# A change to a kernel

A Trainium2 kernel in raw Bass. Each change is traced through the code before it is run; then its result is given, and at the end why.

## The kernel

This version passes the check below. Parts that the changes do not touch are left out, as marked.

~~~python
from contextlib import ExitStack
import concourse.bass as bass
from concourse import mybir
ALU = mybir.AluOpType
ACT = mybir.ActivationFunctionType
AX = mybir.AxisListType
F32 = mybir.dt.float32
BF16 = mybir.dt.bfloat16
I32 = mybir.dt.int32
U32 = mybir.dt.uint32
ds = bass.ds
P = 128
N = 3125
NB = -(-N // P)
NP = NB * P
LAST = N - (NB - 1) * P
D = 256
DH = D // 2
E = 50000
J = -(-E // P)
J += -J % 4
TAIL = E - (P - 1) * J
G = 4
GE = G * P
U = 6
NG = (E + NB * (GE - 1)) // GE
T = NG * G
SPARE = T * P
# ... lines 29 to 32 left out
LN_EPS = 1e-5
# ... lines 34 to 45 left out
EXPERTS = 64
# ... lines 47 to 53 left out
def tagged(nc, name):
    return f"{name}_{nc.next_id()}"
class Shared:
    pass
class Semaphores:
    def __init__(self, nc):
        self.nc, self.held = nc, []
# ... lines 61 to 69 left out
class Chain:
    def __init__(self, eng, sem, base=0):
        self.eng, self.sem, self.base, self.n = eng, sem, base, 0
    def mark(self, ins):
        self.n += 1
        ins.then_inc(self.sem, 1)
        return ins
    def done(self, ins):
        self.mark(ins)
        self.eng.wait_ge(self.sem, self.base + self.n)
# ... lines 80 to 109 left out
class Numbers:
    def __init__(self, nc, eng, table, name, top=NB - 1, ring=U):
        self.eng, self.table, self.top, self.ring = eng, table, top, ring
        self.regs = [eng.alloc_register(tagged(nc, f"{name}{n}_")) for n in range(2 * ring)]
    def load(self, i):
        self.eng.load(self.regs, self.table[:, ds(i * self.ring, 2 * self.ring)])
# ... lines 116 to 120 left out
def rows(dram):
    return dram.rearrange("(b p) c -> p b c", p=P)
def b3(ap, n):
    return ap.unsqueeze(2).to_broadcast([ap.shape[0], ap.shape[1], n])
def mid(ap, n):
    return ap.unsqueeze(1).to_broadcast([ap.shape[0], n, ap.shape[1]])
def load_inputs(nc, k, a):
    with Semaphores(nc) as sem, ExitStack() as ctx:
        s_clear = sem("s_clear")
        s_iota = sem("s_iota")
# ... lines 131 to 145 stand in the diff
                nc.vector.memset(padrec[:, :, 3:4], SPARE).then_inc(s_pad, 1)
                nc.vector.memset(k.ones[:, :], 1.0)
                nc.vector.memset(k.zero[:, :], 0.0)
                dve.wait_ge(s_iota, 2)
                nc.vector.tensor_scalar(k.ident[:, :], k.iota[:, :], pcol[:, 0:1], None, ALU.is_equal).then_inc(s_const, 1)
                nc.vector.tensor_scalar(k.identb[:, :], k.iota[:, :], pcol[:, 0:1], None, ALU.is_equal).then_inc(s_const, 1)
                nc.vector.tensor_scalar(k.tri[:, :], k.iota[:, :], pcol[:, 0:1], None, ALU.is_gt).then_inc(s_const, 1)
            @block.gpsimd
            def _(pool):
                nc.gpsimd.iota(k.iota[:, :], [[1, P]], base=0, channel_multiplier=0,
                               allow_small_or_imprecise_dtypes=True).then_inc(s_iota, 1)
                nc.gpsimd.iota(pcol[:, :], [[0, 1]], base=0, channel_multiplier=1,
# ... lines 158 to 175 stand in the diff
        sb = lambda n, s, d: ctx.enter_context(nc.sbuf_tensor(tagged(nc, n), s, d))
        s_chain = sem("s_chain")
        s_cnt = sem("s_cnt")
        s_tot = sem("s_tot")
        s_gb = sem("s_gb")
        s_gbd = sem("s_gbd")
        blk_i = sb("blk_i", [P, 2, J], I32)
        blk = sb("blk", [P, 2, J], F32)
        loc_i = sb("loc_i", [P, 2, J], I32)
        loc = sb("loc", [P, 2, J], F32)
        mask = sb("mask", [P, NK, 2, J], BF16)
        cnt = sb("cnt", [P, NK, 2], F32)
        bnum = sb("bnum", [P, NK], F32)
        scan = sb("scan", [P, 2, J], F32)
        pos = sb("pos", [P, 2, J], F32)
        onesj = sb("onesj", [P, J], F32)
        gi = sb("gi", [P, 2, NK], I32)
        gf = sb("gf", [P, 2, NK], F32)
        gend = sb("gend", [P, 2, NK], F32)
        offs = sb("offs", [P, 2, NK], F32)
        gb_f = sb("gb_f", [P, 2], F32)
        gb_i = sb("gb_i", [P, 2], I32)
# ... lines 198 to 204 stand in the diff
        with nc.Block() as block:
            @block.gpsimd
            def _(pool):
                nc.gpsimd.iota(bnum[:, :], [[1, NK]], base=0, channel_multiplier=0,
                               allow_small_or_imprecise_dtypes=True).then_inc(s_cnt, 1)
            @block.vector
            def _(dve):
                c = Chain(dve, s_chain)
# ... lines 213 to 221 left out
                with dve.Fori(0, NK) as b:
# ... lines 223 to 226 left out
                nc.vector.tensor_reduce(cnt[:, :, :], mask[:, :, :, :], AX.X, ALU.add).then_inc(s_cnt, 1)
# ... lines 228 to 262 left out
                c.done(nc.vector.tensor_scalar(pos[:, :, :], pos_i[:, :, :], float(T), None, ALU.mult))
                c.done(nc.vector.tensor_tensor(pos[:, :, :], pos[:, :, :], tile_i[:, :, :], ALU.add))
                c.done(nc.vector.scalar_tensor_tensor(out=pos[:, :, :], in0=mask[:, NB, :, :], scalar=float(SPARE),
                                                      in1=pos[:, :, :], op0=ALU.mult, op1=ALU.add))
                for n, col in ((0, 4), (1, 3)):
                    c.mark(nc.vector.tensor_scalar(R[:, :, col], pos[:, n, :], float(SPARE), None, ALU.min))
                c.mark(nc.vector.tensor_scalar(R[:, :, 0], k.keys[:, 1, :], float(NP - 1), None, ALU.min))
                c.mark(nc.vector.tensor_copy(R[:, :, 2].bitcast(F32), k.wts[:, :]))
                c.mark(nc.vector.tensor_copy(R[:, :, 1].bitcast(F32), loc[:, 0, :]))
                dve.wait_ge(s_chain, c.n)
            @block.tensor
            def _(pe):
                pe.wait_ge(s_cnt, NK + 2)
                c2 = cnt[:, :, :].rearrange("p b k -> p (b k)")
                nc.tensor.matmul(pref[:, :], k.tri[:, :], c2, start=True, stop=True)
                nc.tensor.matmul(tot[:, :], k.ones[:, 0:P], c2, start=True, stop=True).then_inc(s_tot, 1)
            @block.sync
            def _(sp):
                sp.wait_ge(s_gb, 1)
                for n in range(2):
                    sp.dma_start(k.gb_d[n, :, :], gb_i[:, n:n + 1]).then_inc(s_gbd, 16)
                sp.wait_ge(s_gbd, 32)
# ... lines 285 to 306 stand in the diff
                zeros = k.acc[:, :, :].rearrange("p b c -> p (b c)")
                fwd = k.fwd_d.rearrange("(p t) c -> p (t c)", p=P)
                chunk = T * W_FWD // FILLS
                for n in range(FILLS):
                    sp.dma_start(fwd[:, n * chunk:(n + 1) * chunk], zeros[:, 0:chunk]).then_inc(s_zeroed, 16)
                for t in range(0, MT, NB):
# ... lines 313 to 368 stand in the diff
        q = k.sems
        nth = lambda t: turn * NG + t
        use = lambda i, j: turn * uses(j) + i
        rec = sb("rec", [P, U, G, 4], I32)
        hs = sb("hs", [P, U, G, width], F32)
# ... lines 374 to 376 left out
        with nc.Block() as block:
            @block.sync
            def _(sp):
                def step(i, j):
                    t = i * U + j
                    if not (isinstance(i, int) and i == 0):
                        sp.wait_ge(q.gather[j], use(i, j) * (16 * G))
                        sp.sem_inc(q.gate_sp, 1)
                        sp.wait_ge(q.oh, nth(t - U + 1))
                        sp.sem_inc(q.gate_sp, 1)
                    sp.dma_start(rec[:, j, :, :], k.rec_d[:, ds(t * G, G), :]).then_inc(q.rec[j], 16)
                pipeline(sp, step, 0)
            @block.gpsimd
            def _(pool):
                def step(i, j):
# ... lines 392 to 395 left out
                    pool.sem_inc(q.gate_pool, 1)
                    for g in range(G):
                        nc.gpsimd.indirect_dma_start(
                            out=hs[:, j, g, :], out_offset=None, in_=table,
                            in_offset=bass.IndirectOffsetOnAxis(ap=rec[:, j, g, 0:1], axis=0)).then_inc(q.gather[j], 16)
                pipeline(pool, step, 0)
            @block.vector
            def _(dve):
# ... lines 404 to 406 left out
                def step(i, j):
                    if now := lagged(i, j, 0):
# ... lines 409 to 412 left out
                        nc.vector.tensor_tensor(oh[:, j % 2, :, :], mid(k.iota[:, :], G),
                                                b3(recf[:, j, :, 1], P), ALU.is_equal).then_inc(q.oh, 1)
# ... lines 415 to 435 left out
def send_messages(nc, k):
    with Semaphores(nc) as sem, ExitStack() as ctx:
        sb = lambda n, s, d=F32: ctx.enter_context(nc.sbuf_tensor(tagged(nc, n), s, d))
# ... lines 439 to 447 left out
        s_sent = [sem(f"s_sent{j}") for j in range(U)]
# ... lines 449 to 457 left out
        with nc.Block() as block:
            @block.sync
            def _(sp):
                def step(i, j):
                    t = i * U + j
                    if not (isinstance(i, int) and i == 0):
                        sp.wait_ge(s_sent[j], i * (16 * G))
                        sp.sem_inc(s_gate_sp, 1)
                    sp.dma_start(rec[:, j, :, :], k.rec_d[:, ds(t * G, G), :]).then_inc(s_rec[j], 16)
                pipeline(sp, step, 0)
            @block.gpsimd
            def _(pool):
                def step(i, j):
                    t = i * U + j
                    pool.wait_ge(s_msg, t + 1)
                    pool.sem_inc(s_gate_pool, 1)
                    for g in range(G):
                        nc.gpsimd.indirect_dma_start(
                            out=k.fwd_d, out_offset=bass.IndirectOffsetOnAxis(ap=rec[:, j, g, 3:4], axis=0),
                            in_=msg[:, j, g, :], in_offset=None, bounds_check=SPARE - 1,
                                oob_is_err=False).then_inc(s_sent[j], 16)
                pipeline(pool, step, 0)
                for j in range(U):
                    pool.wait_ge(s_sent[j], uses(j) * (16 * G))
            @block.vector
            def _(dve):
# ... lines 484 to 486 left out
                def step(i, j):
                    if now := lagged(i, j, 0):
# ... lines 489 to 492 left out
                        V.tensor_tensor(oh[:, j, :, :], mid(k.iota[:, :], G), b3(recf[:, j, :, 1], P), ALU.is_equal).then_inc(s_oh, 1)
                    if last := lagged(i, j, 1):
                        i1, j1, t = last
                        V.tensor_scalar(loc[:, j1 % 2, :], rec[:, j1, :, 0], P - 1, None, ALU.bitwise_and).then_inc(s_loc, 1)
                        if not (isinstance(t, int) and t < U):
                            dve.wait_ge(s_sent[j1], i1 * (16 * G))
# ... lines 499 to 501 left out
                        V.tensor_tensor(msg[:, j1, :, 0:DH], psM[:, j1 % 2, :].rearrange("p (g c) -> p g c", g=G),
                                        b3(recf[:, j1, :, 2], DH), ALU.mult).then_inc(s_msg, 1)
                pipeline(dve, step, 1)
            @block.scalar
            def _(act):
                def step(i, j):
                    t = i * U + j
                    act.wait_ge(s_turned, t + 1)
                    if not (isinstance(i, int) and i == 0):
                        act.wait_ge(s_got, t - U + 1)
                    nc.scalar.activation(ohT[:, j, :, :].rearrange("p g e -> p (g e)"), psT[:, j % 2, :], ACT.Copy).then_inc(s_ohT, 1)
                pipeline(act, step, 0)
# ... lines 514 to 536 left out
def receive_messages(nc, k, accF):
    with Semaphores(nc) as sem, ExitStack() as ctx:
        sb = lambda n, s, d=F32: ctx.enter_context(nc.sbuf_tensor(tagged(nc, n), s, d))
        cols = DH + 1
        q = k.sems
# ... lines 542 to 552 left out
        s_clear = sem("s_clear")
# ... lines 554 to 557 left out
        with nc.Block() as block:
            @block.sync
            def _(sp):
                def step(i, j):
                    t = i * U + j
                    if not (isinstance(i, int) and i == 0):
                        sp.wait_ge(q.gather[j], i * (16 * G))
                        sp.sem_inc(q.gate_sp, 1)
                        sp.wait_ge(s_msg, t - U + 1)
                        sp.sem_inc(q.gate_sp, 1)
                    sp.dma_start(rec[:, j, :, :], k.rec_d[:, ds(t * G, G), :]).then_inc(q.rec[j], 16)
                    if not (isinstance(i, int) and i == 0):
                        sp.wait_ge(s_vF, t - U + 1)
                        sp.sem_inc(q.gate_sp, 1)
                    sp.dma_start(fw[:, j, :, :], fwd[:, ds(t * G, G), :]).then_inc(s_fw[j], 16)
                pipeline(sp, step, 0)
            @block.gpsimd
            def _(pool):
                def step(i, j):
# ... lines 577 to 580 left out
                    pool.sem_inc(q.gate_pool, 1)
                    for g in range(G):
                        nc.gpsimd.indirect_dma_start(
                            out=hs[:, j, g, :], out_offset=None, in_=k.tab_bwd,
                            in_offset=bass.IndirectOffsetOnAxis(ap=rec[:, j, g, 0:1], axis=0)).then_inc(q.gather[j], 16)
                pipeline(pool, step, 0)
            @block.vector
            def _(dve):
                V = nc.vector
                V.memset(k.acc[:, :, :], 0.0).then_inc(s_clear, 1)
                V.memset(accF[:, :, :], 0.0).then_inc(s_clear, 1)
                V.memset(msg[:, :, :, :], 1.0).then_inc(s_clear, 1)
                dve.wait_ge(s_clear, 3)
                blocks = Numbers(nc, dve, k.gb[:, 0, :], "block")
                blocksF = Numbers(nc, dve, k.gb[:, 1, :], "blockF")
                def step(i, j):
                    if now := lagged(i, j, 0):
# ... lines 598 to 609 left out
                        V.tensor_tensor(msg[:, j % 2, :, 0:DH], hs[:, j, :, :], b3(recf[:, j, :, 2], DH), ALU.mult).then_inc(s_msg, 1)
# ... lines 611 to 644 left out
def weighted_means(nc, k, a):
    send_messages(nc, k)
    with ExitStack() as ctx:
        sem = lambda n: ctx.enter_context(nc.semaphore(tagged(nc, n)))
# ... lines 649 to 652 left out
        with nc.Block() as block:
            @block.vector
            def _(dve):
                c = Chain(dve, s_deg)
                parts = ((0, k.acc, DH), (1, accF, 0))
                for key, v, _ in parts:
                    c.mark(nc.vector.tensor_scalar(k.deg[:, key, :], v[:, :, DH], 1.0, None, ALU.max))
                dve.wait_ge(s_deg, c.n)
                c.done(nc.vector.reciprocal(rdeg[:, :, :], k.deg[:, :, :]))
                for key, v, _ in parts:
                    c.mark(nc.vector.tensor_tensor(v[:, :, 0:DH], v[:, :, 0:DH], b3(rdeg[:, key, :], DH), ALU.mult))
                dve.wait_ge(s_deg, c.n)
                for key, v, lo in parts:
                    c.mark(nc.vector.tensor_tensor(k.X[:, :, lo:lo + DH], k.X[:, :, lo:lo + DH], v[:, :, 0:DH], ALU.add))
def block_steps(eng, step, lag):
    step(0)
    with eng.Fori(1, NB) as b:
# ... lines 670 to 672 left out
def paired_blocks(eng, step, lag):
    for b in range(3):
        step(b, b % 2)
    with eng.Fori(1, (NB - 1) // 2) as i:
        step(i * 2 + 1, 1)
        step(i * 2 + 2, 0)
    for b in range(NB, NB + lag):
        step(b, b % 2)
def block_before(b, lag):
    if isinstance(b, int) and not 0 <= b - lag < NB:
# ... lines 683 to 689 stand in the diff
        s_sd = sem("s_sd")
        s_rs = sem("s_rs")
        s_st = sem("s_st")
        root = sb("root", [P, 2, NB], F32)
        rs = sb("rs", [P, 2, NB], F32)
        with nc.Block() as block:
            @block.scalar
            def _(act):
                nc.scalar.activation(root[:, :, :], k.deg[:, :, :], ACT.Sqrt).then_inc(s_sd, 1)
            @block.vector
            def _(dve):
                dve.wait_ge(s_sd, 1)
                nc.vector.reciprocal(rs[:, :, :], root[:, :, :]).then_inc(s_rs, 1)
                dve.wait_ge(s_rs, 1)
                nc.vector.tensor_tensor(k.acc[:, :, 0:D], k.H[:, :, 0:D], b3(rs[:, 1, :], D), ALU.mult).then_inc(s_rs, 1)
            @block.sync
            def _(sp):
                sp.wait_ge(s_rs, 2)
                sp.dma_start(rows(k.tab_gc), k.acc[:, :, 0:D]).then_inc(s_st, 16)
                sp.wait_ge(s_st, 16)
# ... lines 710 to 737 left out
        with nc.Block() as block:
            @block.sync
            def _(sp):
                for n, w in enumerate((a["L1_gnn_W_gc"], a["L1_gnn_W_res"])):
                    sp.dma_start(W[:, n, :, :], w.rearrange("(c p) n -> p c n", p=P)).then_inc(s_w, 16)
                sp.dma_start(Wg[:, :, :], a["L1_gnn_Wg"].rearrange("(c p) n -> p c n", p=P)).then_inc(s_w, 16)
                for n, v in enumerate((a["L1_gnn_b_gc"], a["L1_gnn_b_res"])):
                    sp.dma_start(bias2[:, n, :], v.unsqueeze(0)).then_inc(s_w, 16)
                sp.dma_start(bg[:, :], a["L1_gnn_bg"].unsqueeze(0)).then_inc(s_w, 16)
            @block.vector
            def _(dve):
                dve.wait_ge(s_w, 6 * 16)
                nc.vector.tensor_tensor(bias[:, :], bias2[:, 0, :], bias2[:, 1, :], ALU.add).then_inc(s_bias, 1)
                def step(b):
                    if not (isinstance(b, int) and b == NB):
                        if not (isinstance(b, int) and b == 0):
                            dve.wait_ge(s_t1, b)
                        nc.vector.tensor_scalar(mh[:, 0, :], pick(k.acc, b, slice(0, D)).rearrange("p a c -> p (a c)"),
                                                rs[:, 0, ds(b, 1)], None, ALU.mult).then_inc(s_ms, 1)
# ... lines 757 to 767 left out
            def _(act):
                def step(b):
                    if not (isinstance(b, int) and b == NB):
                        if not (isinstance(b, int) and b == 0):
                            act.wait_ge(s_t1, b)
                            act.sem_inc(s_gate, 1)
# ... lines 774 to 784 left out
                    if not (isinstance(b, int) and b == NB):
                        act.wait_ge(s_y, b + 1)
                        act.sem_inc(s_gate, 1)
                        nc.scalar.activation(pick(k.Y, b, slice(None)).rearrange("p a c -> p (a c)"), xs[:, :],
                                             ACT.Copy).then_inc(s_yc, 1)
                s_gate = sem("s_gate")
# ... lines 791 to 827 left out
def route(nc, k, a):
    with ExitStack() as ctx:
        sb = lambda n, s, d=F32: ctx.enter_context(nc.sbuf_tensor(tagged(nc, n), s, d))
        sem = lambda n: ctx.enter_context(nc.semaphore(tagged(nc, n)))
# ... lines 832 to 865 left out
        with nc.Block() as block:
            @block.gpsimd
            def _(pool):
                nc.gpsimd.iota(enum[:, :], [[1, EXPERTS]], base=0, channel_multiplier=0,
                               allow_small_or_imprecise_dtypes=True).then_inc(s_iota, 1)
                nc.gpsimd.iota(node[:, :], [[P, NB]], base=0, channel_multiplier=1,
                               allow_small_or_imprecise_dtypes=True).then_inc(s_iota, 1)
                nc.gpsimd.iota(beyond[:, :, :], [[0, 2], [0, NB]], base=MT * P, channel_multiplier=1,
                               allow_small_or_imprecise_dtypes=True).then_inc(s_iota, 1)
            @block.vector
            def _(dve):
# ... lines 877 to 898 left out
                V.tensor_tensor(ex[:, 0, :], top[:, 1, :], top[:, 0, :], ALU.subtract).then_inc(s_exp, 1)
# ... lines 900 to 942 left out
            def _(act):
                act.wait_ge(s_exp, 1)
                nc.scalar.activation(ex[:, 1, :], ex[:, 0, :], ACT.Exp).then_inc(s_exp, 1)
            @block.tensor
            def _(pe):
                pe.wait_ge(s_exp, 1)
                for n in range(NC):
                    r = flat(cnt)[:, n * CH:(n + 1) * CH]
                    nc.tensor.matmul(pre[:, n, 0:CH], k.tri[:, :], r, start=True, stop=True)
                    mm = nc.tensor.matmul(tot[:, n, 0:CH], k.ones[:, 0:P], r, start=True, stop=True)
                mm.then_inc(s_pre, 1)
            @block.sync
            def _(sp):
                sp.wait_ge(s_et, 1)
                sp.dma_start(k.et_d, et_i[:, :]).then_inc(s_etd, 16)
                sp.wait_ge(s_etd, 16)
                sp.dma_start(k.et[:, UE:UE + P], k.et_d.rearrange("p a -> (p a)").unsqueeze(0)).then_inc(s_etd, 16)
                sp.wait_ge(s_etd, 32)
    RING = 5
    with ExitStack() as ctx:
        sb = lambda n, s, d=F32: ctx.enter_context(nc.sbuf_tensor(tagged(nc, n), s, d))
        sem = lambda n: ctx.enter_context(nc.semaphore(tagged(nc, n)))
        s_row = [sem(f"s_row{n}") for n in range(RING)]
        s_put = [sem(f"s_put{n}") for n in range(RING)]
        s_gate = sem("s_gate")
        row = sb("row", [P, RING, D])
        to = sb("to", [P, RING, 2], I32)
        with nc.Block() as block:
            @block.vector
            def _(dve):
                with dve.Fori(0, NB // RING) as i:
                    for n in range(RING):
                        b = i * RING + n
                        dve.wait_ge(s_put[n], i * 32)
                        nc.vector.tensor_copy(row[:, n:n + 1, :], pick(k.Y, b, slice(None))).then_inc(s_row[n], 1)
                        nc.vector.tensor_copy(to[:, n:n + 1, :], pick(k.slot_put, b, slice(None))).then_inc(s_row[n], 1)
            @block.gpsimd
            def _(pool):
                with pool.Fori(0, NB // RING) as i:
                    for n in range(RING):
                        pool.wait_ge(s_row[n], i * 2 + 2)
                        pool.sem_inc(s_gate, 1)
                        for m in range(TOP_K):
                            nc.gpsimd.indirect_dma_start(
                                out=k.xbuf, out_offset=bass.IndirectOffsetOnAxis(ap=to[:, n, m:m + 1], axis=0),
                                in_=row[:, n, :], in_offset=None, bounds_check=MT * P - 1,
                                oob_is_err=False).then_inc(s_put[n], 16)
                for n in range(RING):
                    pool.wait_ge(s_put[n], NB // RING * 32)
def experts(nc, k, a):
    with ExitStack() as ctx:
        sb = lambda n, s, d=F32: ctx.enter_context(nc.sbuf_tensor(tagged(nc, n), s, d))
        sem = lambda n: ctx.enter_context(nc.semaphore(tagged(nc, n)))
# ... lines 996 to 1009 left out
        s_gate = sem("s_gate")
# ... lines 1011 to 1027 left out
        with nc.Block() as block:
            @block.sync
            def _(sp):
                sp.dma_start(b1[:, :], a["L1_gnn_b1"]).then_inc(s_b1, 16)
                tiles = Numbers(nc, sp, k.et[:, :], "expert", EXPERTS - 1, UE)
                def step(i, n):
                    t = i * UE + n
                    e = tiles.at(n, 0)
                    if late(t, UE):
                        sp.wait_ge(s_h, t - UE + 1)
                        sp.sem_inc(s_gate, 1)
                    sp.dma_start(x[:, n, :], k.xbuf_t[ds(t, 1), :, :].rearrange("a p c -> (a p) c")).then_inc(s_x[n], 16)
                    sp.dma_start(w1[:, n, :, :], a["L1_gnn_w1"][ds(e, 1), :, :].rearrange("a (c p) h -> p (a c) h", p=P)).then_inc(s_w[n], 16)
                    if late(t, UE):
                        sp.wait_ge(s_y, t - UE + 1)
                        sp.sem_inc(s_gate, 1)
                    sp.dma_start(w2[:, n, :, :], a["L1_gnn_w2"][ds(e, 1), :, :].rearrange("a (c p) h -> p (a c) h", p=P)).then_inc(s_w[n], 16)
                    if late(t, UE):
                        sp.wait_ge(s_ys, t - UE + 1)
                        sp.sem_inc(s_gate, 1)
                    sp.dma_start(b2[:, n, :], a["L1_gnn_b2"][ds(e, 1), :].rearrange("a c -> (a c)").partition_broadcast(P)).then_inc(s_w[n], 16)
                pipeline(sp, step, 0, MT, tiles, UE)
            @block.gpsimd
            def _(pool):
                def step(i, n):
                    t = i * UE + n
                    pool.wait_ge(s_ys, t + 1)
                    pool.sem_inc(s_gate2, 1)
                    pool.dma_start(k.ybuf_t[ds(t, 1), :, :].rearrange("a p c -> (a p) c"), y[:, n, :]).then_inc(s_out[n], 16)
                pipeline(pool, step, 0, MT, ring=UE)
                for n in range(UE):
                    pool.wait_ge(s_out[n], MT // UE * 16)
# ... lines 1060 to 1134 left out
def combine(nc, k, a):
    RING = 5
    with ExitStack() as ctx:
        sb = lambda n, s, d=F32: ctx.enter_context(nc.sbuf_tensor(tagged(nc, n), s, d))
        sem = lambda n: ctx.enter_context(nc.semaphore(tagged(nc, n)))
# ... lines 1140 to 1142 left out
        s_gate = sem("s_gate")
# ... lines 1144 to 1151 left out
        mean = sb("mean", [P, D])
        var = sb("var", [P, D])
# ... lines 1154 to 1156 left out
        with nc.Block() as block:
            @block.sync
            def _(sp):
                for n, v in enumerate((a["L1_gnn_gamma"], a["L1_gnn_beta"])):
                    sp.dma_start(aff[:, n, :], v.partition_broadcast(P)).then_inc(s_gb, 16)
            @block.gpsimd
            def _(pool):
                with pool.Fori(0, NB // RING) as i:
                    for n in range(RING):
                        pool.wait_ge(s_from[n], i + 1)
                        pool.sem_inc(s_gate, 1)
                        for m in range(TOP_K):
                            nc.gpsimd.indirect_dma_start(
                                out=row[:, n, m, :], out_offset=None, in_=k.ybuf,
                                in_offset=bass.IndirectOffsetOnAxis(ap=frm[:, n, m:m + 1], axis=0)).then_inc(s_get[n], 16)
            @block.vector
            def _(dve):
# ... lines 1174 to 1188 left out
                c.done(V.tensor_scalar(mean[:, :], ps[:, 0, 0:D], 1.0 / N, None, ALU.mult))
                c.done(V.tensor_tensor(Yf, Yf, mid(mean[:, :], NB), ALU.subtract))
                dve.wait_ge(s_sum, 2)
                c.done(V.tensor_scalar(var[:, :], ps[:, 1, 0:D], 1.0 / N, BN_EPS, ALU.mult, ALU.add))
                dve.wait_ge(s_sd, 1)
                c.done(V.reciprocal(var[:, :], std[:, :]))
                dve.wait_ge(s_gb, 32)
                c.done(V.tensor_tensor(var[:, :], var[:, :], aff[:, 0, :], ALU.mult))
                c.done(V.tensor_tensor(Yf, Yf, mid(var[:, :], NB), ALU.mult))
                c.done(V.tensor_tensor(Yf, Yf, mid(aff[:, 1, :], NB), ALU.add))
                c.done(V.tensor_tensor(k.X[:, :, :], k.X[:, :, :], Yf, ALU.add))
            @block.scalar
            def _(act):
                act.wait_ge(s_bn, 2)
                nc.scalar.activation(k.acc[:, :, 0:D], Yf, ACT.Square).then_inc(s_sq, 1)
                act.wait_ge(s_bn, 3)
                nc.scalar.activation(std[:, :], var[:, :], ACT.Sqrt).then_inc(s_sd, 1)
            @block.tensor
            def _(pe):
                for n, (src, wait) in enumerate(((k.Y, (s_add, 2 * NB)), (k.acc, (s_sq, 1)))):
                    pe.wait_ge(*wait)
                    nc.tensor.matmul(ps[:, n, 0:D], k.ones[0:LAST, 0:P], src[0:LAST, NB - 1, 0:D], start=True, stop=False)
                    for b in range(NB - 1):
# ... lines 1212 to 1218 stand in the diff
        q = k.sems
        HN = sb("HN", [P, NB, D])
        betas = sb("betas", [P, L2_LAYERS])
        peak = sb("peak", [P, NB])
        ss = sb("ss", [P, NB])
# ... lines 1224 to 1234 left out
        rec = sb("rec", [P, U, G, 4], I32)
# ... lines 1236 to 1260 left out
            def _(sp):
                sp.dma_start(betas[:, :], a["L2_gnn_betas"].partition_broadcast(P)).then_inc(s_beta, 16)
                sp.wait_ge(s_beta, 16)
            @block.vector
            def _(dve):
                nc.vector.memset(k.H[:, :, D + 1:W_AGNN], 1.0)
        with nc.Fori(0, L2_LAYERS) as layer:
            with nc.Block() as block:
                @block.scalar
                def _(act):
                    nc.scalar.activation(HN[:, :, :], k.H[:, :, 0:D], ACT.Square).then_inc(s_sq, 1)
                    act.wait_ge(s_node, layer * 5 + 2)
                    nc.scalar.activation(rn[:, :], ss[:, :], ACT.Sqrt).then_inc(s_sq, 1)
# ... lines 1274 to 1286 left out
                def _(sp):
                    sp.wait_ge(s_node, layer * 5 + 3)
                    sp.dma_start(rows(k.tab_agnn), k.H[:, :, 0:W_AGNN]).then_inc(s_tab, 16)
                    sp.wait_ge(s_tab, layer * 16 + 16)
                    sp.sem_inc(q.gate_sp, 1)
            with nc.Block() as block:
# ... lines 1293 to 1296 left out
                def _(sp):
                    def step(i, j):
                        t = i * U + j
                        if not (isinstance(i, int) and i == 0):
                            sp.wait_ge(q.gather[j], use(i, j) * (16 * G))
                            sp.sem_inc(q.gate_sp, 1)
                            sp.wait_ge(q.oh, nth(t - U + 1))
                            sp.sem_inc(q.gate_sp, 1)
                        sp.dma_start(rec[:, j, :, :], k.rec_d[:, ds(t * G, G), :]).then_inc(q.rec[j], 16)
                    pipeline(sp, step, 0)
                @block.gpsimd
                def _(pool):
                    def step(i, j):
# ... lines 1310 to 1313 left out
                        pool.sem_inc(q.gate_pool, 1)
                        for g in range(G):
                            nc.gpsimd.indirect_dma_start(
                                out=hs[:, j, g, :], out_offset=None, in_=k.tab_agnn,
                                in_offset=bass.IndirectOffsetOnAxis(ap=rec[:, j, g, 0:1], axis=0)).then_inc(q.gather[j], 16)
                    pipeline(pool, step, 0)
                @block.vector
                def _(dve):
                    V = nc.vector
                    blocks = Numbers(nc, dve, k.gb[:, 0, :], "block")
                    def step(i, j):
# ... lines 1325 to 1335 left out
                        if old:
# ... lines 1337 to 1339 left out
                            V.tensor_tensor(tt[:, h3, :], lg[:, h3, :], psQ[:, 0:G], ALU.subtract).then_inc(q.tt, 1)
# ... lines 1341 to 1359 left out
                        if mid_:
                            dve.wait_ge(q.b, flow(t2) + 1)
                            dve.wait_ge(q.ev, flow(t2) + 1)
                            dve.sem_inc(q.gate_dve, 1)
# ... lines 1364 to 1377 left out
                        if mid_:
                            dve.wait_ge(q.m, flow(t2) + 1)
                            V.tensor_tensor(df[:, h2:h2 + 1], at, mn[:, h2:h2 + 1], ALU.subtract).then_inc(q.df, 1)
                        weighted(2, 3)
                        if mid_:
                            dve.wait_ge(q.df, flow(t2) + 1)
                            dve.sem_inc(q.gate_dve, 1)
# ... lines 1385 to 1460 left out
            with nc.Block() as block:
                @block.vector
                def _(dve):
                    c = Chain(dve, s_end, layer * 4)
                    V = nc.vector
                    c.done(V.tensor_scalar(ss[:, :], k.acc[:, :, D + 1], 1e-16, None, ALU.add))
                    c.done(V.reciprocal(rn[:, :], ss[:, :]))
                    c.done(V.tensor_tensor(HN[:, :, :], k.acc[:, :, 0:D], b3(rn[:, :], D), ALU.mult))
                    c.mark(V.tensor_scalar(k.H[:, :, 0:D], HN[:, :, :], 0.0, None, ALU.max))
        s_x = sem("s_x")
        with nc.Block() as block:
            @block.vector
            def _(dve):
# ... lines 1474 to 1480 stand in the diff
        q = k.sems
        W = sb("W", [P, L3_LAYERS, 2, W_GAT + HEADS])
        att = sb("att", [P, 2, L3_LAYERS, D])
        prod = sb("prod", [P, 2, 2, D])
# ... lines 1485 to 1487 left out
        sp_ = sb("sp", [P, NB, 2, HEADS])
        smax = sb("smax", [P, NB, HEADS])
        part = sb("part", [P, NB, HEADS])
        heads = sb("heads", [P, 1], I32)
# ... lines 1492 to 1548 left out
            def _(pool):
                nc.gpsimd.iota(node[:, :], [[P, NB]], base=0, channel_multiplier=1,
                               allow_small_or_imprecise_dtypes=True).then_inc(s_first, 1)
# ... lines 1552 to 1565 left out
        with nc.Fori(0, L3_LAYERS) as layer:
            with ExitStack() as node:
# ... lines 1568 to 1571 left out
                with nc.Block() as block:
# ... lines 1573 to 1575 left out
                    def _(dve):
                        V = nc.vector
                        V.tensor_copy(bnow[:, :], bcol[:, ds(layer, 1), :].rearrange("p a c -> p (a c)")).then_inc(s_bn, 1)
                        def step(b, slot):
                            if now := block_before(b, 0):
# ... lines 1581 to 1583 left out
                                V.tensor_tensor(xs[:, slot, :].rearrange("p (h c) -> p h c", h=HEADS),
                                                row(k.acc, b0, W_GAT).rearrange("p (h c) -> p h c", h=HEADS)[:, :, 0:C_HEAD],
                                                b3(row(den, b0, HEADS), C_HEAD), ALU.mult).then_inc(s_xs, 1)
                            if old := block_before(b, 2):
# ... lines 1588 to 1590 left out
                                V.tensor_copy(pick(sp_, b2, 0, slice(None)).rearrange("p a c -> p (a c)"),
                                              psH[:, slot, W_GAT:W_GAT + HEADS]).then_inc(s_h, 1)
# ... lines 1593 to 1611 left out
                    def _(pool):
                        pool.wait_ge(s_xs, nth(NB))
                        pool.sem_inc(q.gate_pool, 1)
                        nc.gpsimd.memset(k.acc[:, LB:, :], 0.0)
# ... lines 1616 to 1648 left out
                    def _(sp):
                        sp.wait_ge(s_node, layer * 11 + 5)
                        sp.dma_start(rows(k.tab_gat), k.H[:, :, :]).then_inc(s_tab, 16)
                        sp.wait_ge(s_tab, layer * 16 + 16)
                        sp.sem_inc(q.gate_sp, 1)
            with ExitStack() as grp:
# ... lines 1655 to 1681 left out
                with nc.Block() as block:
# ... lines 1683 to 1690 left out
                    def _(sp):
                        def step(i, j):
                            t = i * U + j
                            if not (isinstance(i, int) and i == 0):
                                sp.wait_ge(q.gather[j], use(i, j) * (16 * G))
                                sp.sem_inc(q.gate_sp, 1)
                                sp.wait_ge(q.oh, nth(t - U + 1))
                                sp.sem_inc(q.gate_sp, 1)
                            sp.dma_start(rec[:, j, :, :], k.rec_d[:, ds(t * G, G), :]).then_inc(q.rec[j], 16)
                        pipeline(sp, step, 0)
                    @block.gpsimd
                    def _(pool):
                        def step(i, j):
# ... lines 1704 to 1707 left out
                            pool.sem_inc(q.gate_pool, 1)
                            for g in range(G):
                                nc.gpsimd.indirect_dma_start(
                                    out=hs[:, j, g, :], out_offset=None, in_=k.tab_gat,
                                    in_offset=bass.IndirectOffsetOnAxis(ap=rec[:, j, g, 0:1], axis=0)).then_inc(q.gather[j], 16)
                        pipeline(pool, step, 0)
                    @block.vector
                    def _(dve):
                        V = nc.vector
                        blocks = Numbers(nc, dve, k.gb[:, 0, :], "block")
                        def step(i, j):
# ... lines 1719 to 1755 left out
                            if old:
                                dve.wait_ge(s_lg, own(t) * 2 + 2)
                                V.tensor_tensor(g3(t3), g3(t2_), q3[:, :, 1, :], ALU.subtract).then_inc(q.tt, 1)
# ... lines 1759 to 1780 left out
                            if mid_:
# ... lines 1782 to 1784 left out
                                V.tensor_tensor(df[:, h2, :], at(peak), top[:, h2, :], ALU.subtract).then_inc(q.df, 1)
# ... lines 1786 to 1788 left out
                                dve.sem_inc(q.gate_dve, 1)
# ... lines 1790 to 1802 left out
                    def _(act):
                        def step(i, j):
# ... lines 1805 to 1825 left out
                            if now:
# ... lines 1827 to 1836 left out
                                nc.scalar.activation(oh[:, j, :, :].rearrange("p g e -> p (g e)"), away[:, :, :].rearrange("p g e -> p (g e)"),
                                                     ACT.Relu, bias=1.0, scale=-1.0).then_inc(q.oh, 1)
# ... lines 1839 to 1893 left out
                def _(dve):
                    c = Chain(dve, s_end, layer * 2)
                    c.done(nc.vector.tensor_scalar(smax[:, :, :], A4[:, :, :, C_HEAD], 1e-30, None, ALU.max))
                    c.mark(nc.vector.reciprocal(den[:, :, :], smax[:, :, :]))
# ... lines 1898 to 1900 left out
        with nc.Block() as block:
            @block.scalar
            def _(act):
                act.wait_ge(s_norm, 2)
                nc.scalar.activation(k.acc[:, :, 0:D], F, ACT.Square).then_inc(s_sq, 1)
                act.wait_ge(s_norm, 3)
                nc.scalar.activation(rt[:, :], nrm[:, :], ACT.Sqrt).then_inc(s_sq, 1)
# ... lines 1908 to 1923 left out
def build(nc, a, stop=99):
    with ExitStack() as ctx:
        sb = lambda n, s, d: ctx.enter_context(nc.sbuf_tensor(tagged(nc, n), s, d))
        k = Shared()
        k.X = sb("X", [P, NB, D], F32)
        k.H = sb("H", [P, NB, W_ROW], F32)
# ... lines 1930 to 1939 left out
        k.rec_d = nc.dram_tensor("rec_d", (P, T, 4), I32).ap()
        k.rec_rows = k.rec_d.rearrange("p t c -> (p t) c")
        k.fwd_d = nc.dram_tensor("fwd_d", (SPARE, W_FWD), F32).ap()
        k.gb_d = nc.dram_tensor("gb_d", (2, P, 1), I32).ap()
        k.tab_bwd = nc.dram_tensor("tab_bwd", (NP, DH), F32).ap()
# ... lines 1945 to 1951 left out
        k.et_d = nc.dram_tensor("et_d", (P, 1), I32).ap()
        sem = lambda n: ctx.enter_context(nc.semaphore(n))
        q = k.sems = Shared()
# ... lines 1955 to 1969 left out
        q.e = sem("s_e")
        q.msg3 = sem("s_msg3")
        q.ln = sem("s_ln")
        q.ln_sq = sem("s_ln_sq")
# ... lines 1974 to 1979 stand in the diff
        k.norms = 0
# ... lines 1981 to 1992 stand in the diff
                msb = lambda n, s, d: moe.enter_context(nc.sbuf_tensor(n, s, d))
                k.Y = msb("Y", [P, NB, D], F32)
                k.gate = msb("gate", [P, TOP_K, NB], F32)
                k.slot_put = msb("slot_put", [P, NB, TOP_K], I32)
                k.slot_get = msb("slot_get", [P, NB, TOP_K], I32)
                k.et = msb("et", [1, P + 2 * UE], I32)
                with nc.sbuf_tensor("logits", [P, NB, EXPERTS], F32) as logits:
# ... lines 2000 to 2009 left out
def store(nc, k, a):
    with ExitStack() as ctx:
        s_out = ctx.enter_context(nc.semaphore(tagged(nc, "s_out")))
        with nc.Block() as block:
            @block.sync
            def _(sp):
                sp.dma_start(rows(a["out"][0:(NB - 1) * P, :]), k.X[:, 0:NB - 1, :]).then_inc(s_out, 16)
                sp.dma_start(a["out"][(NB - 1) * P:N, :], k.X[0:LAST, NB - 1, :]).then_inc(s_out, 16)
                sp.wait_ge(s_out, 32)
# ... lines 2019 to 2035 left out
~~~

## The check

Each version is built for the chip and then run in the instruction-level simulator with its race detector on. The run must end, and the outputs must be finite and agree with the reference within bounds. A version can fail by a data race, a semaphore race, a deadlock, NaN or inf, wrong values, a read of memory that it has not written, or a refusal by the build. The simulator fills memory that was never written with NaN and refuses most reads of bytes that still belong to an earlier tile.

## Change 1, to the kernel above

~~~diff
--- before.py
+++ after.py
@@ -131,15 +131,15 @@
         s_const = sem("s_const")
         s_in = sem("s_in")
         s_pad = sem("s_pad")
-        s_padout = sem("s_padout")
-        padrec = ctx.enter_context(nc.sbuf_tensor(tagged(nc, "padrec"), [P, T, 4], I32))
+        q = k.sems
+        padrec = k.padrec
         pcol = k.pcol
         with nc.Block() as block:
             @block.vector
             def _(dve):
-                nc.vector.memset(k.X[:, NB - 1, :], 0.0).then_inc(s_clear, 1)
                 nc.vector.memset(k.keys[:, :, :], NP).then_inc(s_clear, 1)
                 nc.vector.memset(k.wts[:, :], 0.0).then_inc(s_clear, 1)
+                nc.vector.memset(k.X[:, NB - 1, :], 0.0).then_inc(s_clear, 1)
                 nc.vector.memset(padrec[:, :, :], 0).then_inc(s_pad, 1)
                 dve.wait_ge(s_pad, 1)
                 nc.vector.memset(padrec[:, :, 1:2].bitcast(F32), NOWHERE).then_inc(s_pad, 1)
@@ -158,18 +158,17 @@
                                allow_small_or_imprecise_dtypes=True).then_inc(s_iota, 1)
             @block.sync
             def _(sp):
-                sp.dma_start(k.X[:, 0:NB - 1, :], rows(a["x"][0:(NB - 1) * P, :])).then_inc(s_in, 16)
                 sp.wait_ge(s_clear, 3)
-                sp.dma_start(k.X[0:LAST, NB - 1, :], a["x"][(NB - 1) * P:N, :]).then_inc(s_in, 16)
                 for n, key in enumerate((a["dst"], a["src"])):
                     sp.dma_start(k.keys[0:P - 1, n, :], key[0:(P - 1) * J].rearrange("(p j) -> p j", j=J)).then_inc(s_in, 16)
                     sp.dma_start(k.keys[P - 1:P, n, 0:TAIL], key[(P - 1) * J:E].unsqueeze(0)).then_inc(s_in, 16)
                 sp.dma_start(k.wts[0:P - 1, :], a["edge_weight"][0:(P - 1) * J].rearrange("(p j) -> p j", j=J)).then_inc(s_in, 16)
                 sp.dma_start(k.wts[P - 1:P, 0:TAIL], a["edge_weight"][(P - 1) * J:E].unsqueeze(0)).then_inc(s_in, 16)
+                sp.dma_start(k.X[:, 0:NB - 1, :], rows(a["x"][0:(NB - 1) * P, :])).then_inc(q.x, 16)
+                sp.dma_start(k.X[0:LAST, NB - 1, :], a["x"][(NB - 1) * P:N, :]).then_inc(q.x, 16)
                 sp.wait_ge(s_pad, 3)
-                sp.dma_start(k.rec_d, padrec[:, :, :]).then_inc(s_padout, 16)
-                sp.wait_ge(s_in, 8 * 16)
-                sp.wait_ge(s_padout, 16)
+                sp.dma_start(k.rec_d, padrec[:, :, :]).then_inc(q.padout, 16)
+                sp.wait_ge(s_in, 6 * 16)
 def sort_edges(nc, k):
     NK = NB + 1
     with Semaphores(nc) as sem, ExitStack() as ctx:
@@ -198,7 +197,6 @@
         pos_i = sb("pos_i", [P, 2, J], I32)
         tile_i = sb("tile_i", [P, 2, J], I32)
         R = sb("R", [P, J, 5], I32)
-        slot = sb("slot", [P, 2, G, 5], I32)
         pref = ctx.enter_context(nc.psum_tensor(tagged(nc, "pref"), [P, NK * 2], F32))
         tot = ctx.enter_context(nc.psum_tensor(tagged(nc, "tot"), [P, NK * 2], F32))
         le = sb("le", [P, 2, NB], F32)
@@ -285,22 +283,20 @@
                 for n in range(2):
                     sp.dma_start(k.gb[:, n, U:U + P], k.gb_d[n, :, :].rearrange("g k -> k g")).then_inc(s_gbd, 16)
                 sp.wait_ge(s_gbd, 64)
-        s_slot = [sem(f"s_slot{n}") for n in range(2)]
-        s_sent = [sem(f"s_sent{n}") for n in range(2)]
-        s_gate = sem("s_gate")
-        Rf = R[:, :, :].rearrange("p j c -> p (j c)")
-        STEPS = J // (2 * G)
+        s_sent = sem("s_sent")
+        AHEAD = 8
+        norm = Norm(nc, k, sb)
         s_zero = sem("s_zero")
         s_zeroed = sem("s_zeroed")
         with nc.Block() as block:
             @block.vector
             def _(dve):
                 nc.vector.memset(k.acc[:, :, :], 0.0).then_inc(s_zero, 1)
-                with dve.Fori(0, STEPS) as i:
-                    for n in range(2):
-                        dve.wait_ge(s_sent[n], i * (16 * G))
-                        nc.vector.tensor_copy(slot[:, n, :, :].rearrange("p g c -> p (g c)"),
-                                              Rf[:, ds((i * 2 + n) * (G * 5), G * 5)]).then_inc(s_slot[n], 1)
+                dve.wait_ge(k.sems.x, 32)
+                norm.on_vector(dve)
+            @block.scalar
+            def _(act):
+                norm.on_scalar(act)
             @block.sync
             def _(sp):
                 sp.wait_ge(s_zero, 1)
@@ -313,56 +309,61 @@
                     n = min(NB, MT - t)
                     sp.dma_start(rows(k.xbuf[t * P:(t + n) * P, :]), k.acc[:, 0:n, 0:D]).then_inc(s_zeroed, 16)
                 sp.wait_ge(s_zeroed, (-(-MT // NB) + FILLS) * 16)
+                sp.wait_ge(k.sems.ln_h, norm.n * 2 + 2)
+                sp.dma_start(rows(k.tab_bwd), k.H[:, :, DH:D]).then_inc(k.sems.ln_st, 16)
+                sp.wait_ge(k.sems.ln_st, 16)
             @block.gpsimd
             def _(pool):
-                with pool.Fori(0, STEPS) as i:
-                    for n in range(2):
-                        pool.wait_ge(s_slot[n], i + 1)
-                        pool.sem_inc(s_gate, 1)
-                        for g in range(G):
-                            nc.gpsimd.indirect_dma_start(
-                                out=k.rec_rows, out_offset=bass.IndirectOffsetOnAxis(ap=slot[:, n, g, 4:5], axis=0),
-                                in_=slot[:, n, g, 0:4], in_offset=None, bounds_check=SPARE - 1,
-                                oob_is_err=False).then_inc(s_sent[n], 16)
-                for n in range(2):
-                    pool.wait_ge(s_sent[n], STEPS * 16 * G)
-def layernorm(nc, k, write):
+                pool.wait_ge(k.sems.padout, 16)
+                for j in range(J):
+                    if j % AHEAD == 0 and j > AHEAD:
+                        pool.wait_ge(s_sent, (j - AHEAD) * 16)
+                    nc.gpsimd.indirect_dma_start(
+                        out=k.rec_rows, out_offset=bass.IndirectOffsetOnAxis(ap=R[:, j, 4:5], axis=0),
+                        in_=R[:, j, 0:4], in_offset=None, bounds_check=SPARE - 1, oob_is_err=False).then_inc(s_sent, 16)
+                pool.wait_ge(s_sent, J * 16)
+class Norm:
+    def __init__(self, nc, k, sb):
+        self.nc, self.k = nc, k
+        self.n = k.norms
+        k.norms += 1
+        self.sq = sb("sq", [P, NB, D], F32)
+        self.mean = sb("mean", [P, NB], F32)
+        self.var = sb("var", [P, NB], F32)
+        self.rstd = sb("rstd", [P, NB], F32)
+    def on_vector(self, dve):
+        nc, k, q, n = self.nc, self.k, self.k.sems, self.n
+        sq, mean, var, rstd = self.sq, self.mean, self.var, self.rstd
+        c = Chain(dve, q.ln, n * 6)
+        Hf = k.H[:, :, 0:D]
+        c.done(nc.vector.tensor_reduce(mean[:, :], k.X[:, :, :], AX.X, ALU.add))
+        c.done(nc.vector.tensor_scalar(mean[:, :], mean[:, :], 1.0 / D, None, ALU.mult))
+        c.done(nc.vector.tensor_tensor(Hf, k.X[:, :, :], b3(mean[:, :], D), ALU.subtract))
+        dve.wait_ge(q.ln_sq, n + 1)
+        c.done(nc.vector.tensor_reduce(var[:, :], sq[:, :, :], AX.X, ALU.add))
+        c.done(nc.vector.tensor_scalar(var[:, :], var[:, :], 1.0 / D, LN_EPS, ALU.mult, ALU.add))
+        dve.wait_ge(q.ln_sd, n + 1)
+        c.done(nc.vector.reciprocal(rstd[:, :], mean[:, :]))
+        nc.vector.tensor_tensor(sq[:, :, :], Hf, b3(rstd[:, :], D), ALU.mult).then_inc(q.ln_h, 1)
+    def on_scalar(self, act):
+        nc, k, q, n = self.nc, self.k, self.k.sems, self.n
+        sq, mean, var = self.sq, self.mean, self.var
+        act.wait_ge(q.ln, n * 6 + 3)
+        nc.scalar.activation(sq[:, :, :], k.H[:, :, 0:D], ACT.Square).then_inc(q.ln_sq, 1)
+        act.wait_ge(q.ln, n * 6 + 5)
+        nc.scalar.activation(mean[:, :], var[:, :], ACT.Sqrt).then_inc(q.ln_sd, 1)
+        act.wait_ge(q.ln_h, n * 2 + 1)
+        nc.scalar.activation(k.H[:, :, 0:D], sq[:, :, :], ACT.Relu).then_inc(q.ln_h, 1)
+def layernorm(nc, k):
     with ExitStack() as ctx:
-        sb = lambda n, s, d: ctx.enter_context(nc.sbuf_tensor(tagged(nc, n), s, d))
-        q = k.sems
-        n = k.norms
-        k.norms += 1
-        sq = sb("sq", [P, NB, D], F32)
-        mean = sb("mean", [P, NB], F32)
-        var = sb("var", [P, NB], F32)
-        rstd = sb("rstd", [P, NB], F32)
+        norm = Norm(nc, k, lambda n, s, d: ctx.enter_context(nc.sbuf_tensor(tagged(nc, n), s, d)))
         with nc.Block() as block:
             @block.vector
             def _(dve):
-                c = Chain(dve, q.ln, n * 6)
-                Hf = k.H[:, :, 0:D]
-                c.done(nc.vector.tensor_reduce(mean[:, :], k.X[:, :, :], AX.X, ALU.add))
-                c.done(nc.vector.tensor_scalar(mean[:, :], mean[:, :], 1.0 / D, None, ALU.mult))
-                c.done(nc.vector.tensor_tensor(Hf, k.X[:, :, :], b3(mean[:, :], D), ALU.subtract))
-                dve.wait_ge(q.ln_sq, n + 1)
-                c.done(nc.vector.tensor_reduce(var[:, :], sq[:, :, :], AX.X, ALU.add))
-                c.done(nc.vector.tensor_scalar(var[:, :], var[:, :], 1.0 / D, LN_EPS, ALU.mult, ALU.add))
-                dve.wait_ge(q.ln_sd, n + 1)
-                c.done(nc.vector.reciprocal(rstd[:, :], mean[:, :]))
-                nc.vector.tensor_tensor(sq[:, :, :], Hf, b3(rstd[:, :], D), ALU.mult).then_inc(q.ln_h, 1)
+                norm.on_vector(dve)
             @block.scalar
             def _(act):
-                act.wait_ge(q.ln, n * 6 + 3)
-                nc.scalar.activation(sq[:, :, :], k.H[:, :, 0:D], ACT.Square).then_inc(q.ln_sq, 1)
-                act.wait_ge(q.ln, n * 6 + 5)
-                nc.scalar.activation(mean[:, :], var[:, :], ACT.Sqrt).then_inc(q.ln_sd, 1)
-                act.wait_ge(q.ln_h, n * 2 + 1)
-                nc.scalar.activation(k.H[:, :, 0:D], sq[:, :, :], ACT.Relu).then_inc(q.ln_h, 1)
-            @block.sync
-            def _(sp):
-                if write:
-                    sp.wait_ge(q.ln_h, n * 2 + 2)
-                    sp.wait_ge(q.ln_st, 16 * write(sp, q.ln_st))
+                norm.on_scalar(act)
 def sum_messages(nc, k, turn, table, width):
     with ExitStack() as ctx:
         sb = lambda n, s, d: ctx.enter_context(nc.sbuf_tensor(tagged(nc, n), s, d))
@@ -683,7 +684,7 @@
         return None
     return (b - lag,)
 def graph_conv(nc, k, a):
-    layernorm(nc, k, None)
+    layernorm(nc, k)
     with ExitStack() as ctx:
         sb = lambda n, s, d: ctx.enter_context(nc.sbuf_tensor(tagged(nc, n), s, d))
         sem = lambda n: ctx.enter_context(nc.semaphore(tagged(nc, n)))
@@ -1212,7 +1213,7 @@
                         mm = nc.tensor.matmul(ps[:, n, 0:D], k.ones[:, 0:P], src[:, b, 0:D], start=False, stop=(b == NB - 2))
                     mm.then_inc(s_sum, 1)
 def attention_by_angle(nc, k, a):
-    layernorm(nc, k, None)
+    layernorm(nc, k)
     with ExitStack() as ctx:
         sb = lambda n, s, d=F32: ctx.enter_context(nc.sbuf_tensor(tagged(nc, n), s, d))
         sem = lambda n: ctx.enter_context(nc.semaphore(tagged(nc, n)))
@@ -1474,7 +1475,7 @@
                 nc.vector.tensor_tensor(k.X[:, :, :], k.X[:, :, :], k.H[:, :, 0:D], ALU.add).then_inc(s_x, 1)
                 dve.wait_ge(s_x, 1)
 def graph_attention(nc, k, a):
-    layernorm(nc, k, None)
+    layernorm(nc, k)
     with ExitStack() as ctx:
         sb = lambda n, s, d=F32: ctx.enter_context(nc.sbuf_tensor(tagged(nc, n), s, d))
         sem = lambda n: ctx.enter_context(nc.semaphore(tagged(nc, n)))
@@ -1974,6 +1975,8 @@
         q.ln_sd = sem("s_ln_sd")
         q.ln_h = sem("s_ln_h")
         q.ln_st = sem("s_ln_st")
+        q.x = sem("s_x_in")
+        q.padout = sem("s_padout")
         q.gate_sp = sem("s_gate_sp")
         q.gate_pool = sem("s_gate_pool")
         q.gate_dve = sem("s_gate_dve")
@@ -1981,12 +1984,9 @@
         with ExitStack() as early:
             k.keys = early.enter_context(nc.sbuf_tensor(tagged(nc, "keys"), [P, 2, J], I32))
             k.wts = early.enter_context(nc.sbuf_tensor(tagged(nc, "wts"), [P, J], F32))
+            k.padrec = early.enter_context(nc.sbuf_tensor(tagged(nc, "padrec"), [P, T, 4], I32))
             load_inputs(nc, k, a)
             sort_edges(nc, k)
-        def write_halves(sp, s):
-            sp.dma_start(rows(k.tab_bwd), k.H[:, :, DH:D]).then_inc(s, 16)
-            return 1
-        layernorm(nc, k, write_halves)
         weighted_means(nc, k, a)
         if stop > 1:
             with ExitStack() as moe:
~~~

### Trace

1. The hunks in diff order.
 - `load_inputs` setup: `padrec` becomes `k.padrec`, and `s_padout` becomes `q.padout`.
 - `load_inputs` vector: the `k.X` tail memset moves to third place.
 - `load_inputs` sync: the two X loads move after the key and weight loads and count on `q.x`. The `rec_d` fill counts on `q.padout`. The wait on `s_in` falls from `8 * 16` to `6 * 16`, and the wait on `s_padout` behind it goes.
 - `sort_edges` buffers: `slot` goes.
 - `sort_edges` last block: `s_slot`, the two `s_sent[n]` and `s_gate` go. One `s_sent` and `AHEAD = 8` arrive, with a `Norm` holding `sq`, `mean`, `var`, `rstd`. Vector and scalar run the norm, and sync stores `tab_bwd`.
 - `sort_edges` pool: a static loop of J scatters straight from `R`.
 - `layernorm` becomes a wrapper of `Norm`, and three callers lose an argument.
 - `build`: `q.x`, `q.padout` and `k.padrec` are added, and the separate first layernorm with `write_halves` goes.

2. Constants: NB = 25 and LAST = 3125 - 3072 = 53. J = 391, raised to 392, and TAIL = 50000 - 127*392 = 216. NG = 62775 // 512 = 122, T = 488, SPARE = 62464.

3. Clears and loads. Three memsets increment `s_clear`: keys, wts and the X tail. `sp.wait_ge(s_clear, 3)` needs all of them, so their new order is harmless. The key loop issues 2*2 = 4 loads on `s_in` and the weights add 2, so `s_in` ends at 96, which is `6 * 16`. All six are required.

4. Is X read before it lands? The block may now end with both X loads in flight. In the printed lines of `sort_edges` the first reader of `k.X` is `norm.on_vector`, and in front of it stands `dve.wait_ge(k.sems.x, 32)`. The sum 32 needs both loads in full, which is how the Trainium skill's DMA page says a completion may be trusted. Rows 53 to 127 of block 24 are zero from the memset, and the load writes `k.X[0:LAST, NB - 1, :]` only after `s_clear` is 3. This closes.

5. Are the pad records ordered? `sp.wait_ge(s_pad, 3)` precedes the fill of `k.rec_d`. The source `k.padrec` lives in `early`, which outlasts `sort_edges`. The scatters overwrite the same DRAM rows, and `pool.wait_ge(k.sems.padout, 16)` stands before the first one. Only one DMA counts on that semaphore. This closes.

6. The norm as body number 0. `tensor_reduce`, scale and subtract bring `q.ln` to 3. ACT waits 3, squares H into `sq`, and `q.ln_sq` becomes 1. The vector engine waits 1, then reduces and scales, so `q.ln` is 5. ACT waits 5 and writes the square root into `mean`, whose last reader finished under `c.done` at 3. The vector engine waits `ln_sd` 1 and takes the reciprocal. It then overwrites `sq`, whose reader finished at 4, and `ln_h` becomes 1. ACT waits 1 and writes relu into H, and `ln_h` becomes 2. Sync waits `norm.n * 2 + 2` = 2 before it stores `tab_bwd`, then waits 16 for the store. Every cross-engine edge has a wait, and the next norm starts at n = 1 with `ln` base 6.

7. Does the norm collide with the zero fills? The fills read `k.acc`, and the norm touches X, H and its own four buffers. Sync's norm waits come after its `s_zeroed` wait, and no norm engine waits for sync, so there is no cycle.

8. Space. `sq` adds 25 * 256 * 4 = 25600 bytes per partition, and `padrec` lives longer at 488 * 16 = 7808. Against `mask` at 26 * 2 * 392 * 2 = 40768, eight buffers of 3136 and `R` at 7840, this is large. The widths of H and acc (`W_ROW` and others) stand in lines left out, so the total cannot be formed.

9. Scatter sources. `R` was written in the preceding block, whose vector body ends with `dve.wait_ge(s_chain, c.n)`. Nothing in the new block writes `R`, so dropping the `slot` copy loses no protection. `R[:, j, 4:5]` is [128, 1] int32 and `R[:, j, 0:4]` is 16 bytes per partition, the same forms as `slot[:, n, g, 4:5]` and `slot[:, n, g, 0:4]`. GpSimd issues an indirect DMA with SBUF operands, which is legal.

10. The scatter count, by hand. Iterations j = 0 to 15 issue 16 DMAs with no wait on `s_sent`, since `j > AHEAD` is false at 8. At j = 16 the test holds: `pool.wait_ge(s_sent, (16 - 8) * 16)`, which is 128. The DMAs issued so far could bring 16 * 16 = 256. Which increments meet 128? The intended reading is DMAs 0 to 7 complete. Yet DMAs 8 to 15 are in flight and increment the same `s_sent`.

11. Does any order make the reading unique? All run from the pool queue. The Trainium skill's DMA page says a DMA's 16 engines finish independently, that nothing orders DMAs across them, and that two in-flight DMAs sharing one semaphore can let a wait pass before the earlier one has landed. It asks for one semaphore per in-flight slot. So 128 can be made of part of DMA 7 missing and part of DMA 8 present. The wait is met by different sets of increments.

12. Middle and last trips. At j = 200 the wait is 192 * 16 = 3072 while 3200 may arrive. At j = 384 it is 376 * 16 = 6016 while 6144 may arrive. Every throttle wait from j = 16 has eight further DMAs pending. Only the closing `pool.wait_ge(s_sent, J * 16)` = 6272 asks for the full total and is unambiguous.

13. How did the removed code stand? Slot n had its own `s_sent[n]`, and the vector engine waited `i * (16 * G)` before filling that slot. The next four scatters on it could not be issued until the resulting `s_slot[n]` increment. At i = 1 exactly 64 could have arrived, so each wait was for all issued increments. That property goes with the removed block.

14. Does the ambiguity corrupt data? The throttle guards no buffer: `R` is never rewritten and the block closes on the full count. Final values would be right, so the fault lies in the semaphore use alone. A detector that takes completions on one queue as ordered would accept it.

15. Remaining places. Other `layernorm` callers passed `None`, so losing the sync body changes nothing. `weighted_means` reads X and `tab_bwd` after `sort_edges`, which waited for `ln_st`. The X add there follows that block.

16. Weighing. Data edges, counts and the norm chain close. The one fault is the intermediate wait on the shared `s_sent`, first met at j = 16 and present on every schedule because increments of DMAs 8 to 15 are unordered with it. The forecast is a semaphore race; the remaining doubt is whether the detector counts a pure throttle on one queue.

Verdict before the run: it fails with a semaphore race (chance of passing: 33 in 100).

### Result

The version failed with a semaphore race.

~~~text
SemaphoreRace: Pool (I-414) waits for semaphore $142 s_sent_304 >= 128, which can be met by Pool (I-366) (incremented it to 16), Pool (I-369) (incremented it to 32), Pool (I-372) (incremented it to 48), Pool (I-375) (incremented it to 64), Pool (I-378) (incremented it to 80), Pool (I-381) (incremented it to 96), Pool (I-384) (incremented it to 112), Pool (I-387) (incremented it to 128) and also by Pool (I-390) (incremented it to 144), Pool (I-393) (incremented it to 160), Pool (I-396) (incremented it to 176), Pool (I-399) (incremented it to 192), Pool (I-402) (incremented it to 208), Pool (I-405) (incremented it to 224), Pool (I-408) (incremented it to 240), Pool (I-411) (incremented it to 256): on hardware the wait may pass after either.
~~~

## Trying a fix

Steps 10 to 12 found it: the wait for 128 on `s_sent_304`, at `j` = 16, can also be met by I-390 to I-411, DMAs 8 to 15. A repair can make each throttle wait cover everything issued on its semaphore; two semaphores, alternating every `AHEAD` scatters, do that.

~~~diff
--- before.py
+++ after.py
@@ -284,5 +284,5 @@
                     sp.dma_start(k.gb[:, n, U:U + P], k.gb_d[n, :, :].rearrange("g k -> k g")).then_inc(s_gbd, 16)
                 sp.wait_ge(s_gbd, 64)
-        s_sent = sem("s_sent")
+        s_sent = [sem(f"s_sent{n}") for n in range(2)]
         AHEAD = 8
         norm = Norm(nc, k, sb)
@@ -317,10 +317,12 @@
                 pool.wait_ge(k.sems.padout, 16)
                 for j in range(J):
+                    half = j // AHEAD % 2
                     if j % AHEAD == 0 and j > AHEAD:
-                        pool.wait_ge(s_sent, (j - AHEAD) * 16)
+                        pool.wait_ge(s_sent[half], j // (2 * AHEAD) * (AHEAD * 16))
                     nc.gpsimd.indirect_dma_start(
                         out=k.rec_rows, out_offset=bass.IndirectOffsetOnAxis(ap=R[:, j, 4:5], axis=0),
-                        in_=R[:, j, 0:4], in_offset=None, bounds_check=SPARE - 1, oob_is_err=False).then_inc(s_sent, 16)
-                pool.wait_ge(s_sent, J * 16)
+                        in_=R[:, j, 0:4], in_offset=None, bounds_check=SPARE - 1, oob_is_err=False).then_inc(s_sent[half], 16)
+                for n in range(2):
+                    pool.wait_ge(s_sent[n], sum(j // AHEAD % 2 == n for j in range(J)) * 16)
 class Norm:
     def __init__(self, nc, k, sb):
~~~

At `j` = 16 the wait is 128 on semaphore 0, all that DMAs 0 to 7 give; at 24 it is 128 on semaphore 1; at 32 it is 256 on semaphore 0. Later increments are issued after each wait. The 49 groups end at 3200 and 3072. One semaphore is added. The remaining risk is a second fault in the moved norm or early loads, which the stop at `j` = 16 may have hidden. Chance of passing: 86 in 100.

The patched version passed the check.

The run confirms that no second fault lay behind the first in the simulator, the moved norm and early loads included; the patched version was not run on a chip. The patch cures the fault and gives up none of the change: the throttle still waits at the same values of `j`, with at most 16 scatters outstanding. The run did not test any other hunk alone, so none is proven separately. Covering everything issued on a semaphore is one sufficient repair, not the only one: an increment that the wait does not count is also safe when it is ordered after the increments that the wait counts.

## Why change 1 failed

The Trainium skill's DMA page gives the rule: a DMA's engines finish independently, so with two DMAs in flight on one semaphore a wait can pass before the earlier one has landed. Before the change, `s_sent[n]` per slot and the `s_slot[n]` handshake made each wait cover all that had been issued.

On a chip the results would likely be unharmed (not run): the wait protects no bytes, and the failing version also closed on the full `J * 16`.

The trace in hindsight. The forecast was right. Steps 10 and 11 decided it, and step 12's recount holds at j = 200 and j = 384. Step 13 names what protected the older form. The result settles the doubt of steps 14 and 16: when the detector judges this wait on `s_sent`, it does not take the increments of the scatters in flight on one Pool queue as ordered, even for a pure throttle. Step 8 formed no space total because widths are left out; the patched version keeps `norm` and the long-lived `padrec` and passes, so space suffices.

To carry over. When a per-slot ring of DMAs is flattened into a loop throttled on one semaphore, compare each intermediate wait with the total issued so far: if later DMAs in flight count on it too, and nothing orders their increments after the ones that the wait counts, the wait names no particular DMA. Alternating semaphores, each waited at its full issued count, keep the throttle exact.
